# A change to a kernel

A Trainium2 kernel in raw Bass. Each change is traced through the code before it is run; then its result is given, and at the end why.

## The inputs

The reference program's inputs, by name, type and shape:

~~~text
L0_attn_x: float32 [16, 512, 256]
L0_attn_Wqkv: float32 [256, 768]
L0_attn_Wout: float32 [256, 256]
L0_ffn_Wr: float32 [8, 256]
L0_ffn_br: float32 [8]
L0_ffn_Wl1: float32 [8, 256, 1024]
L0_ffn_bl1: float32 [8, 1024]
L0_ffn_Wl2: float32 [8, 512, 256]
L0_ffn_bl2: float32 [8, 256]
L0_ffn_biases_N: float32 [8]
L1_attn_Wq: float32 [256, 256]
L1_attn_bq: float32 [256]
L1_attn_Wk: float32 [256, 256]
L1_attn_bk: float32 [256]
L1_attn_Wv: float32 [256, 256]
L1_attn_bv: float32 [256]
L1_attn_Wo: float32 [256, 256]
L1_attn_bo: float32 [256]
L1_ffn_weight: float32 [256, 256]
~~~

## The kernel

This version passes the check below. Parts that the changes do not touch are left out, as marked.

~~~python
import numpy as np
import concourse.bass as bass
from concourse import mybir
from contextlib import ExitStack
F32 = mybir.dt.float32
F32R = mybir.dt.float32r
BF16 = mybir.dt.bfloat16
I32 = mybir.dt.int32
ALU = mybir.AluOpType
ACT = mybir.ActivationFunctionType
AX = mybir.AxisListType
B, T, D = 16, 512, 256
P = 128
NT = T // P
KC = D // P
H, DH = 16, 16
HG = 4
NG = H // HG
# ... lines 19 to 24 left out
NR = 6
ROWS = NR * DH
AUG = ROWS + 2
# ... lines 28 to 45 left out
def bank_steps(first, width):
    out = []
    for b in range(NT):
        w = width(b)
        per = 512 // w
        out += [(b, h, per, first(b), w) for h in range(0, HG, per)]
# ... lines 52 to 59 left out
def attention(nc, name, x_in, x_out, w_all, w_out, tables, biases, window, scale, consts):
    ident_d, identb_d, masks_d = consts
    if window:
        s_steps = bank_steps(lambda b: max(0, b - 1) * P, lambda b: min(2, b + 1) * P)
        t_steps = bank_steps(lambda b: b * P, lambda b: min(2, NT - b) * P)
    else:
        s_steps = bank_steps(lambda b: 0, lambda b: (b + 1) * P)
        t_steps = bank_steps(lambda b: b * P, lambda b: (NT - b) * P)
    NSG = len(s_steps)
    NS = NSG * NG
    p_width = [w for b, h, per, q0, w in t_steps if h == 0]
    NTAB = tables.shape[0]
    parts_d = nc.dram_tensor(f"{name}_parts_dram", [2, 2, NR, 2, P, T], BF16, kind="Internal").ap()
    nmax_d = nc.dram_tensor(f"{name}_nmax_dram", [2, 2, H, T], BF16, kind="Internal").ap()
    def main_steps(i):
        units = [(g, b) for g in range(NG) for b in range(NT)]
        t_of = {b: [k for k, st in enumerate(t_steps) if st[0] == b] for b in range(NT)}
        def scores(u):
            return [(t_steps[k][2] * t_steps[k][4] + 256, ("T", i, u[0], k)) for k in t_of[u[1]]]
        timed = scores(units[0])
        for n, u in enumerate(units):
            nxt = scores(units[n + 1]) if n + 1 < len(units) else []
            timed += nxt[:1] + [(4 * p_width[u[1]], ("PV", i) + u)] + nxt[1:]
        total, at, out = sum(c for c, _ in timed), 0, []
        for c, st in timed:
            out.append(((at + c / 2) / total, st))
            at += c
        return out
    def turn(i):
        s, m, o = i + 1, i + 2, i - 1
        out = []
        if 0 <= i < B:
            out += [(0.05, ("minus", i, 1, 0)), (0.08, ("minus", i, 1, 1))]
            main = main_steps(i)
            out += main
            done = {st[2]: pos for pos, st in main if st[0] == "PV" and st[3] == NT - 1}
            for g in range(NG):
                out.append((done[g] + 0.001, ("sums", i, g)))
                if g < NG - 1:
                    out.append((done[g] + 0.035, ("flip", i, g)))
            out += [(0.50, ("residual", i))]
            if biases:
                out += [(0.62, ("shift", i))]
        if 0 <= o < B:
            out += [(0.03, ("flip", o, NG - 1)), (0.07, ("back", o, 0)), (0.095, ("back", o, 1)),
                    (0.13, ("out", o, 0)), (0.155, ("out", o, 1))]
        if 0 <= s < B:
            lo, hi = 0.03, 0.97
            out += [(lo + (hi - lo) * (k + 0.5) / NS, ("S", s, k // NSG, k % NSG)) for k in range(NS)]
            out += [(0.01, ("v", s)), (0.53, ("minus", s, 0, 0)), (0.56, ("minus", s, 0, 1))]
        if m == 0:
            out.append((0.0, ("load", m)))
        if 0 <= m + 1 < B:
            out.append((0.25, ("load", m + 1)))
        if 0 <= m < B:
            out += [(0.04, ("stats", m)), (0.10, ("norm", m)), (0.20, ("turn", m, 0)), (0.22, ("turn", m, 1))]
            for a in range(2):
                p = 0.27 + 0.11 * a
                out += [(p, ("project", m, a)), (p + 0.04, ("rope", m, a, 0)), (p + 0.065, ("rope", m, a, 1)),
                        (p + 0.15, ("part", m, a, 0)), (p + 0.21, ("part", m, a, 1)), (p + 0.27, ("store", m, a))]
            out += [(0.70 + 0.04 * g, ("stack", m, g)) for g in range(NG - 1)] + [(1.0, ("stack", m, NG - 1))]
        return out
    order = []
    for i in range(-2, B + 1):
        order += merged([turn(i)])
    bank_use = counted([st for st in order if not (st[0] in ("turn", "out") and st[2])], ("v", "turn", "project", "out"))
    flip_use = counted([st for st in order if st[0] != "minus" or st[3]], ("flip", "back", "minus"))
    ctx = ExitStack()
    with ctx:
        def sb(n, shape, dt=F32):
            return ctx.enter_context(nc.sbuf_tensor(f"{name}_{n}", shape, dt))
        semaphores = []
        def give_back():
            nc.clear_and_free_semaphores(semaphores)
            nc.all_engine_barrier()
        ctx.callback(give_back)
        def sem(n):
            semaphores.append(nc.alloc_semaphore(name=f"{name}_{n}"))
            return semaphores[-1]
        bank = [ctx.enter_context(nc.psum_tensor(f"{name}_bank{i}", [P, 512], F32)) for i in range(8)]
        WB, SB_, TB_, PVB, TRB = bank[0:2], bank[2:4], bank[4:6], bank[6], bank[7]
        wh = sb("wh", [P, KC, 3 * D], F32R)
        wl = sb("wl", [P, KC, 3 * D], F32R)
        wo = sb("wo", [P, KC, D])
# ... lines 144 to 150 stand in the diff
            bob = sb("bob", [P, D])
            boa = sb("boa", [P, D])
        power = sb("power", [P, NT])
        xt = [sb(f"xt{i}", [P, NT, D]) for i in range(2)]
        stats = sb("stats", [P, NT, 6])
        mv = sb("mv", [P, NT, 2])
        ve = sb("ve", [P, NT])
        rstd = sb("rstd", [P, NT])
        lean = sb("lean", [P, NT])
        shift = sb("shift", [P, NT])
        xh = sb("xh", [P, KC, T], F32R)
        xl = sb("xl", [P, KC, T], F32R)
        rt = sb("rt", [P, 4, T])
        qk = sb("qk", [P, 2, 2, T])
        parts = sb("parts", [P, 2, 3, 2, T], BF16)
        qst = [sb(f"qst{i}", [AUG, H, T], BF16) for i in range(2)]
        kst = [sb(f"kst{i}", [AUG, H, T], BF16) for i in range(2)]
        va = [sb(f"va{i}", [P, NT, H, 32]) for i in range(2)]
        nmax = sb("nmax", [P, NT, H])
        nparts = [sb(f"nparts{i}", [P, NT, 2, H // 2], BF16) for i in range(2)]
        nmt = [sb(f"nmt{i}", [H, T], BF16) for i in range(2)]
        pr = [sb(f"pr{b}", [P, HG, p_width[b]]) for b in range(NT)]
        ou = [sb(f"ou{i}", [P, T]) for i in range(2)]
        rec = [sb(f"rec{i}", [P, NT, HG]) for i in range(2)]
        on = sb("on", [P, NT, D])
        ot = sb("ot", [P, KC, T])
        xr = [sb(f"xr{i}", [P, NT, D]) for i in range(2)]
        const_loaded, w_loaded, wh_done, wl_done, fills, bias_step = (
# ... lines 179 to 185 stand in the diff
        if biases:
            bq2, bv2, bo2 = biases
            loads += [(bqk[:, :], bq2), (bob[:, :], bo2.partition_broadcast(P))]
            loads += [(bvc[:, c, 0:1], bv2[c * P:(c + 1) * P].unsqueeze(1)) for c in range(KC)]
        with nc.Block() as block:
            @block.sync
            def _(sp):
                sp.dma_start(w_raw, w_all).then_inc(w_loaded, 16)
                for dst, src in loads:
                    sp.dma_start(dst, src).then_inc(const_loaded, 16)
                sp.wait_ge(const_loaded, 16 * len(loads))
# ... lines 197 to 202 stand in the diff
                for i in range(2):
                    nc.gpsimd.memset(va[i][:, :, :, DH:DH + 1], 1.0).then_inc(fills, 1)
                pool.wait_ge(fills, 4)
            @block.scalar
            def _(act):
                act.wait_ge(w_loaded, 16)
                nc.scalar.copy(wh[:, :, :], w_raw).then_inc(wh_done, 1)
            @block.vector
            def _(dve):
                for i in range(2):
                    nc.vector.memset(kst[i][ROWS:AUG, :, :], 1.0)
                dve.wait_ge(wh_done, 1)
                nc.vector.tensor_tensor(wl[:, :, :], w_raw, wh[:, :, :].bitcast(F32), ALU.subtract)\
                    .then_inc(wl_done, 1)
                dve.wait_ge(wl_done, 1)
                if biases:
                    dve.wait_ge(const_loaded, 16 * len(loads))
                    for c in range(KC):
                        last = nc.vector.tensor_copy(bvc[:, c, 1:P], bvc[:, c, 0:1].broadcast_to([P, P - 1]))
                    last.then_inc(bias_step, 1)
                    dve.wait_ge(bias_step, 2)
                    nc.vector.tensor_tensor(boa[:, :], WB[0][:, 0:D], bob[:, :], ALU.add).then_inc(bias_step, 1)
                    dve.wait_ge(bias_step, 3)
            if biases:
                @block.tensor
                def _(pe):
                    pe.wait_ge(bias_step, 1)
                    for c in range(KC):
                        last = nc.tensor.matmul(WB[0][:, 0:D], bvc[:, c, :], wo[:, c, :], start=(c == 0),
                                                stop=(c == KC - 1))
                    last.then_inc(bias_step, 1)
        x_loaded = [sem(f"x_loaded{i}") for i in range(2)]
        xres_loaded = [sem(f"xres_loaded{i}") for i in range(2)]
        parts_stored = [sem(f"parts_stored{i}") for i in range(2)]
        stack_loaded = [[sem(f"stack_loaded{i}{g}") for g in range(NG)] for i in range(2)]
        nmax_stored = sem("nmax_stored")
        nmax_loaded = [[sem(f"nmax_loaded{i}{half}") for half in range(2)] for i in range(2)]
        y_stored = [sem(f"y_stored{i}") for i in range(2)]
        stats_done = sem("stats_done")
        var_done = sem("var_done")
        ve_done = sem("ve_done")
        rstd_done = sem("rstd_done")
        shift_done = sem("shift_done")
        xn_done = sem("xn_done")
        bank_full = [sem(f"bank_full{n}") for n in range(2)]
        bank_free = [sem(f"bank_free{n}") for n in range(2)]
        xh_done = sem("xh_done")
        xl_done = sem("xl_done")
        qk_rotated = sem("qk_rotated")
        part0_done = sem("part0_done")
        rest1_done = sem("rest1_done")
        part1_done = sem("part1_done")
        part2_done = sem("part2_done")
        s_done = sem("s_done")
        max_done = sem("max_done")
        nhigh_done = sem("nhigh_done")
        nparts_done = sem("nparts_done")
        t_done = sem("t_done")
        exp_done = sem("exp_done")
        pv_done = sem("pv_done")
        pv_copied = sem("pv_copied")
        flip_full = sem("flip_full")
        flip_free = sem("flip_free")
        rec_done = sem("rec_done")
        res_done = sem("res_done")
        block = ctx.enter_context(nc.Block())
        @block.sync
        def _(sp):
            for st in order:
                if st[0] == "load":
                    m = st[1]
                    if m >= 2:
                        sp.wait_ge(bank_full[1], bank_use["turn", m - 2, 0] + 1)
                    sp.dma_start(xt[m % 2][:, :, :], x_in[m].rearrange("(t p) d -> p t d", p=P))\
                        .then_inc(x_loaded[m % 2], 16)
                elif st[0] == "residual":
                    i = st[1]
                    sp.wait_ge(y_stored[i % 2], 16 * (i // 2))
                    sp.dma_start(xr[i % 2][:, :, :], x_in[i].rearrange("(t p) d -> p t d", p=P))\
                        .then_inc(xres_loaded[i % 2], 16)
# ... lines 283 to 290 left out
                elif st[0] == "stack":
# ... lines 292 to 295 left out
                    sp.wait_ge(t_done, max(0, (m - 2) * NS + (g + 1) * NSG))
                    for a, dst in enumerate((qst, kst)):
                        rows = parts_d[m % 2, a].rearrange("r b p n -> (r b p) n").rearrange("(d h) n -> d h n", h=H)
                        sp.dma_start(dst[m % 2][0:ROWS, g * HG:(g + 1) * HG, :], rows[:, g * HG:(g + 1) * HG, :])\
                            .then_inc(stack_loaded[m % 2][g], 16)
                elif st[0] == "minus" and st[3] == 1:
# ... lines 302 to 305 left out
                    sp.dma_start(qst[s % 2][ROWS:AUG, half * H // 2:(half + 1) * H // 2, :],
# ... lines 307 to 316 left out
        def _(pool):
            for st in order:
# ... lines 319 to 329 left out
                elif st[0] == "rope" and st[3] == 1:
                    m, a = st[1:3]
                    at = 2 * m + a
                    pool.wait_ge(bank_free[1], bank_use["project", m, a] + 1)
                    pool.wait_ge(part2_done, max(0, at - 1))
                    nc.gpsimd.tensor_tensor(qk[:, a, 0, :], rt[:, 0, :], rt[:, 1, :], ALU.subtract)
                    nc.gpsimd.tensor_tensor(qk[:, a, 1, :], rt[:, 2, :], rt[:, 3, :], ALU.add).then_inc(qk_rotated, 1)
                elif st[0] == "part":
                    m, a, p = st[1:]
                    at = 2 * m + a
                    if p == 0:
                        pool.wait_ge(part0_done, at + 1)
                        nc.gpsimd.tensor_tensor(qk[:, a], qk[:, a], parts[:, a, 0], ALU.subtract)\
                            .then_inc(rest1_done, 1)
                    else:
                        pool.wait_ge(part1_done, at + 1)
                        nc.gpsimd.tensor_tensor(parts[:, a, 2], qk[:, a], parts[:, a, 1], ALU.subtract)\
                            .then_inc(part2_done, 1)
                elif st[0] == "shift":
                    i = st[1]
                    pool.wait_ge(xres_loaded[i % 2], 16 * (i // 2 + 1))
                    nc.gpsimd.tensor_tensor(xr[i % 2][:, :, :], xr[i % 2][:, :, :],
                                            boa[:, :].unsqueeze(1).broadcast_to([P, NT, D]), ALU.add)\
                        .then_inc(res_done, 1)
        @block.scalar
        def _(act):
            for st in order:
                if st[0] == "norm":
                    m = st[1]
                    act.wait_ge(shift_done, m + 1)
                    for t in range(NT):
                        last = nc.scalar.activation(xt[m % 2][:, t, :], xt[m % 2][:, t, :], ACT.Identity,
                                                    bias=shift[:, t:t + 1], scale=rstd[:, t:t + 1])
# ... lines 363 to 369 left out
                elif st[0] == "part":
                    m, a, p = st[1:]
                    at = 2 * m + a
                    if p == 0:
                        act.wait_ge(qk_rotated, at + 1)
                        act.wait_ge(parts_stored[a], 16 * len(STORED[a]) * m)
                        nc.scalar.copy(parts[:, a, 0], qk[:, a]).then_inc(part0_done, 1)
                    else:
                        act.wait_ge(rest1_done, at + 1)
                        nc.scalar.copy(parts[:, a, 1], qk[:, a]).then_inc(part1_done, 1)
                elif st[0] == "v":
                    s = st[1]
                    act.wait_ge(pv_done, max(0, s - 1) * NG * NT)
                    for n in range(2):
                        act.wait_ge(bank_full[n], bank_use[st] + 1)
                        nc.scalar.copy(va[s % 2][:, 2 * n:2 * n + 2, :, 0:DH],
                                       WB[n][:, :].rearrange("p (t h d) -> p t h d", t=2, h=H))\
                            .then_inc(bank_free[n], 1)
                elif st[0] == "minus" and st[3] == 1:
                    s, half = st[1:3]
                    act.wait_ge(flip_full, flip_use[st] + 1)
                    act.wait_ge(nmax_stored, 16 * max(0, 2 * s + half - 1))
                    nc.scalar.copy(nmt[half][:, :], TRB[0:H, 0:T // 2].bitcast(BF16)).then_inc(flip_free, 1)
                elif st[0] == "T":
                    i, g, k = st[1:]
                    b, h, per, q0, w = t_steps[k]
                    at = i * NS + g * NSG + k
                    act.wait_ge(t_done, at + 1)
                    if h == 0:
                        act.wait_ge(pv_done, max(0, i * NG * NT + (g - 1) * NT + b + 1))
                    nc.scalar.activation(pr[b][:, h:h + per, :],
                                         TB_[at % 2][:, 0:per * w].rearrange("p (h w) -> p h w", h=per),
                                         ACT.Exp, scale=scale).then_inc(exp_done, 1)
                elif st[0] == "sums":
                    i, g = st[1:]
                    at = i * NG + g
                    act.wait_ge(pv_done, i * NG * NT + (g + 1) * NT)
                    if at >= 2:
                        act.wait_ge(flip_full, flip_use["flip", (at - 2) // NG, (at - 2) % NG] + 1)
                    nc.scalar.copy(ou[g % 2][:, :], PVB[:, :]).then_inc(pv_copied, 1)
                elif st[0] == "back":
                    o, c = st[1:]
                    act.wait_ge(flip_full, flip_use[st] + 1)
                    if o:
                        act.wait_ge(bank_full[1], bank_use["out", o - 1, 0] + 1)
                    nc.scalar.copy(ot[:, c, :], TRB[:, :]).then_inc(flip_free, 1)
        @block.vector
        def _(dve):
            for st in order:
                if st[0] == "stats":
                    m = st[1]
                    dve.wait_ge(x_loaded[m % 2], 16 * (m // 2 + 1))
                    for t in range(NT):
                        last = nc.vector.bn_stats(stats[:, t, :], xt[m % 2][:, t, :])
                    last.then_inc(stats_done, 1)
                    dve.wait_ge(stats_done, m + 1)
                    dve.wait_ge(shift_done, m)
                    for t in range(NT):
                        last = nc.vector.bn_aggr(mv[:, t, :], stats[:, t, :])
                    last.then_inc(var_done, 1)
                elif st[0] == "turn":
                    m, c = st[1:]
                    dve.wait_ge(xh_done, KC * m + c + 1)
                    nc.vector.tensor_tensor(xl[:, c, :], WB[c][:, :], xh[:, c, :].bitcast(F32), ALU.subtract)\
                        .then_inc(bank_free[c], 1)
                elif st[0] == "rope":
                    m, a, half = st[1:]
                    ca, sa, cb, sb_ = (0, 1, 0, 1) if NTAB == 2 else range(4 * a, 4 * a + 4)
                    dve.wait_ge(bank_full[half], bank_use["project", m, a] + 1)
                    if half == 0:
                        dve.wait_ge(qk_rotated, 2 * m + a)
                    for n, tb in ((0, ca), (3, sb_)) if half == 0 else ((1, sa), (2, cb)):
                        if biases:
                            last = nc.vector.scalar_tensor_tensor(
                                rt[:, n, :], WB[half][:, :], bqk[:, 2 * a + half:2 * a + half + 1], tab[:, tb, :],
                                ALU.add, ALU.mult)
                        else:
                            last = nc.vector.tensor_tensor(rt[:, n, :], WB[half][:, :], tab[:, tb, :], ALU.mult)
                    last.then_inc(bank_free[half], 1)
                elif st[0] == "S":
                    s, g, n = st[1:]
                    qb, h, per, _, w = s_steps[n]
                    at = s * NS + g * NSG + n
# ... lines 453 to 461 stand in the diff
                    if s:
                        dve.wait_ge(flip_full, flip_use["minus", s - 1, half, 1] + 1)
                    heads = nmax[:, :, half * H // 2:(half + 1) * H // 2]
                    nc.vector.tensor_copy(nparts[half][:, :, 0, :], heads).then_inc(nhigh_done, 1)
                    dve.wait_ge(nhigh_done, 2 * s + half + 1)
                    nc.vector.tensor_tensor(nparts[half][:, :, 1, :], heads, nparts[half][:, :, 0, :], ALU.subtract)\
                        .then_inc(nparts_done, 1)
                elif st[0] == "flip":
                    i, g = st[1:]
                    at = i * NG + g
                    by_head = TRB[:, :].rearrange("p (t j r) -> p t j r", t=NT, j=HG)
                    dve.wait_ge(flip_full, flip_use[st] + 1)
                    nc.vector.reciprocal(rec[g % 2][:, :, :], by_head[:, :, :, DH]).then_inc(rec_done, 1)
                    dve.wait_ge(rec_done, at + 1)
                    if g == 0 and i:
                        dve.wait_ge(flip_full, flip_use["back", i - 1, 1] + 1)
                    nc.vector.tensor_tensor(
                        on[:, :, g * HG * DH:(g + 1) * HG * DH].rearrange("p t (j d) -> p t j d", d=DH),
                        by_head[:, :, :, 0:DH], rec[g % 2][:, :, :].unsqueeze(3).broadcast_to([P, NT, HG, DH]),
                        ALU.mult).then_inc(flip_free, 1)
                elif st[0] == "out":
                    o, n = st[1:]
                    if biases:
                        dve.wait_ge(res_done, o + 1)
                    else:
                        dve.wait_ge(xres_loaded[o % 2], 16 * (o // 2 + 1))
                    dve.wait_ge(bank_full[n], bank_use["out", o, 0] + 1)
                    nc.vector.tensor_tensor(xr[o % 2][:, 2 * n:2 * n + 2, :],
                                            WB[n][:, :].rearrange("p (t d) -> p t d", t=2),
                                            xr[o % 2][:, 2 * n:2 * n + 2, :], ALU.add)\
                        .then_inc(bank_free[n], 1)
        @block.tensor
        def _(pe):
            def product(out, lhs, rhs, n):
                k = 0
                for c in range(KC):
                    for l, r in ((0, 0), (1, 0), (0, 1)):
                        last = nc.tensor.matmul(out, lhs[l](c), rhs[r](c), start=(k == 0), stop=(k == 3 * KC - 1))
                        k += 1
                return last
            def mask_it(out, rhs):
                return nc.tensor.matmul(out, identb[:, :], rhs, start=False, stop=True, skip_group_check=True)
            for st in order:
                if st[0] == "turn":
                    m, c = st[1:]
                    pe.wait_ge(xn_done, m + 1)
                    pe.wait_ge(bank_free[c], bank_use["turn", m, 0])
                    for t in range(NT):
                        last = nc.tensor.transpose(WB[c][:, t * P:(t + 1) * P], xt[m % 2][:, t, c * P:(c + 1) * P],
                                                   ident[:, :])
                    last.then_inc(bank_full[c], 1)
                elif st[0] == "project":
                    m, a = st[1:]
                    for n in range(2):
                        col = (2 * a + n) * P
                        pe.wait_ge(bank_free[n], bank_use[st])
                        if a == 0:
                            pe.wait_ge(bank_free[1], bank_use[st])
                        product(WB[n][:, :], [lambda c: wh[:, c, col:col + P], lambda c: wl[:, c, col:col + P]],
                                [lambda c: xh[:, c, :], lambda c: xl[:, c, :]], T).then_inc(bank_full[n], 1)
                elif st[0] == "v":
                    s = st[1]
                    for n in range(2):
                        pe.wait_ge(bank_free[n], bank_use[st])
                        for t in range(2 * n, 2 * n + 2):
                            last = product(WB[n][:, (t % 2) * D:(t % 2 + 1) * D],
                                           [lambda c: xh[:, c, t * P:(t + 1) * P], lambda c: xl[:, c, t * P:(t + 1) * P]],
                                           [lambda c: wh[:, c, 2 * D:], lambda c: wl[:, c, 2 * D:]], D)
                        last.then_inc(bank_full[n], 1)
                elif st[0] == "S":
                    s, g, n = st[1:]
                    qb, h, per, k0, w = s_steps[n]
                    at = s * NS + g * NSG + n
                    if n == 0:
                        pe.wait_ge(stack_loaded[s % 2][g], 32 * (s // 2 + 1))
                    pe.wait_ge(max_done, max(0, at - 1))
                    out = SB_[at % 2]
# ... lines 539 to 551 stand in the diff
                    pe.wait_ge(flip_free, flip_use[st])
                    for t in range(NT):
                        last = nc.tensor.transpose(TRB[0:H, t * P // 2:(t + 1) * P // 2].bitcast(BF16),
                                                   nparts[half][:, t].rearrange("p r h -> p (r h)"), identb[:, :])
                    last.then_inc(flip_full, 1)
                elif st[0] == "T":
                    i, g, n = st[1:]
                    b, h, per, q0, w = t_steps[n]
                    at = i * NS + g * NSG + n
                    if n == 0 and g in (0, 2):
                        pe.wait_ge(nmax_loaded[i % 2][g // 2], 16 * (i // 2 + 1))
                    pe.wait_ge(exp_done, max(0, at - 1))
                    q, k = qst[i % 2], kst[i % 2]
                    out = TB_[at % 2]
                    for j in range(per):
                        hh = g * HG + h + j
# ... lines 568 to 577 stand in the diff
                        pe.wait_ge(pv_copied, i * NG + g)
                    if (g, b) == (0, 0):
                        for n in range(2):
                            pe.wait_ge(bank_free[n], bank_use["v", i] + 1)
                    n = max(k for k, step in enumerate(t_steps) if step[0] == b)
                    _, _, _, q0, w = t_steps[n]
                    pe.wait_ge(exp_done, i * NS + g * NSG + n + 1)
                    for j in range(HG):
                        last = nc.tensor.matmul(PVB[32 * j:32 * (j + 1), q0:q0 + w], va[i % 2][:, b, g * HG + j, :],
                                                pr[b][:, j, :], start=(b == 0), stop=(b == NT - 1), skip_group_check=True)
                    last.then_inc(pv_done, 1)
                elif st[0] == "flip":
                    i, g = st[1:]
                    pe.wait_ge(pv_copied, i * NG + g + 1)
                    pe.wait_ge(flip_free, flip_use[st])
                    for t in range(NT):
                        last = nc.tensor.transpose(TRB[:, t * P:(t + 1) * P], ou[g % 2][:, t * P:(t + 1) * P], ident[:, :])
                    last.then_inc(flip_full, 1)
                elif st[0] == "back":
                    o, c = st[1:]
                    pe.wait_ge(flip_free, flip_use[st])
                    for t in range(NT):
                        last = nc.tensor.transpose(TRB[:, t * P:(t + 1) * P], on[:, t, c * P:(c + 1) * P], ident[:, :])
                    last.then_inc(flip_full, 1)
                elif st[0] == "out":
                    o, n = st[1:]
                    pe.wait_ge(bank_free[n], bank_use["out", o, 0])
                    if n == 0:
                        pe.wait_ge(flip_free, flip_use["back", o, 1] + 1)
                    for t in range(2 * n, 2 * n + 2):
                        for c in range(KC):
                            last = nc.tensor.matmul(WB[n][:, (t % 2) * D:(t % 2 + 1) * D], ot[:, c, t * P:(t + 1) * P],
                                                    wo[:, c, :], start=(c == 0), stop=(c == KC - 1))
                    last.then_inc(bank_full[n], 1)
TILE = T
REGION = B * T + TILE
TILES = ((2 * B * T + NE * (TILE - 1)) // TILE + 1) // 2 * 2
FC = FF // P
def turns_of_two(fori, step, count):
    step(None, Seq(None, 0))
    step(Seq(None, 0), Seq(None, 1))
    step(Seq(None, 1), Seq(None, 2))
    with fori(1, count // 2 - 1) as pair:
        for c in range(2):
            step(Seq(pair, c), Seq(pair, c + 1))
    step(Seq(None, count - 2), Seq(None, count - 1))
    step(Seq(None, count - 1), None)
def route(nc, x_in, xs, wr_d, br_d, bn_d, below_d, before_d, ident_d, choice):
    gate, place, expert, taken = choice
    ctx = ExitStack()
    with ctx:
        def sb(n, shape, dt=F32):
            return ctx.enter_context(nc.sbuf_tensor(f"r_{n}", shape, dt))
        def sem(n):
            return ctx.enter_context(nc.semaphore(f"r_{n}"))
        bank = [ctx.enter_context(nc.psum_tensor(f"r_bank{i}", [P, 512], F32)) for i in range(8)]
        SCORES, PLACES = bank[4], bank[5]
        ident = sb("ident", [P, P])
        below = sb("below", [P, NE, NE])
        before = sb("before", [P, P], BF16)
        ones = sb("ones", [P, P], BF16)
        numbers = sb("numbers", [P, NE])
        wr = sb("wr", [P, KC, NE])
        wrh = sb("wrh", [P, KC, NE], F32R)
        wrl = sb("wrl", [P, KC, NE], F32R)
        brb = sb("brb", [P, NE])
        bnb = sb("bnb", [P, NE])
        power = sb("power", [P, NT])
        xt = [sb(f"xt{i}", [P, NT, D]) for i in range(2)]
        xn = [sb(f"xn{i}", [P, NT, D]) for i in range(2)]
        stats = sb("stats", [P, NT, 6])
        mv = sb("mv", [P, NT, 2])
        ve = sb("ve", [P, NT])
        rstd = sb("rstd", [P, NT])
        xh = sb("xh", [P, KC, T], F32R)
        xl = sb("xl", [P, KC, T], F32R)
        sc = sb("sc", [P, NT, NE])
        bs = sb("bs", [P, NT, NE])
        ex = sb("ex", [P, NT, NE])
        gt = sb("gt", [P, NT, NE, NE])
# ... lines 658 to 667 left out
        row = [sb(f"row{i}", [P, 2, NT], I32) for i in range(2)]
# ... lines 669 to 686 left out
        with nc.Block() as block:
            @block.sync
            def _(sp):
                loads = ((ident[:, :], ident_d), (below[:, :, :], below_d.partition_broadcast(P)),
# ... lines 691 to 708 left out
        with nc.Block() as block:
# ... lines 710 to 755 left out
            def _(dve):
# ... lines 757 to 762 left out
                def step(s, m):
# ... lines 764 to 775 left out
                    if s:
# ... lines 777 to 782 left out
                        then(nc.vector.tensor_tensor(
                            sc[:, :, :], SCORES[:, 0:NT * NE].rearrange("p (t e) -> p t e", e=NE),
                            brb[:, :].unsqueeze(1).broadcast_to([P, NT, NE]), ALU.add))
                        nc.vector.tensor_tensor(bs[:, :, :], sc[:, :, :],
                                                bnb[:, :].unsqueeze(1).broadcast_to([P, NT, NE]), ALU.add)
                        then(nc.vector.tensor_reduce(red[:, 0, :], sc[:, :, :], AX.X, ALU.max))
# ... lines 789 to 796 left out
                        then(nc.vector.tensor_reduce(rank[:, :, :], gt[:, :, :, :], AX.X, ALU.add))
# ... lines 798 to 803 left out
                        then(nc.vector.tensor_reduce(red[:, 1, :], ex[:, :, :], AX.X, ALU.add))
# ... lines 805 to 810 left out
                        nc.vector.tensor_reduce(who[:, :, :], picked[:, 1], AX.X, ALU.add)
                        then(nc.vector.tensor_reduce(weight[:, :, :], picked[:, 0], AX.X, ALU.add))
                        then(nc.vector.tensor_tensor(red[:, 2, :], weight[:, 0, :], weight[:, 1, :], ALU.add))
                        then(nc.vector.reciprocal(red[:, 3, :], red[:, 2, :]))
                        at = bass.ds(s.index() * NT, NT)
                        nc.vector.tensor_copy(expert[:, :, at], who[:, :, :])
                        then(nc.vector.tensor_tensor(gate[:, :, at], weight[:, :, :],
# ... lines 818 to 831 left out
                    if s:
# ... lines 833 to 838 left out
                        next_(nc.vector.tensor_tensor(
                            pos[:, :, :], PLACES[:, 0:NT * NE].rearrange("p (t e) -> p t e", e=NE),
                            taken[:, :].unsqueeze(1).broadcast_to([P, NT, NE]), ALU.add))
                        nc.vector.tensor_tensor(taken[:, :], PLACES[:, NT * NE:(NT + 1) * NE], taken[:, :], ALU.add)
                        next_(nc.vector.tensor_tensor(picked[:, 2], hot[:, :, :, :], choices(pos[:, :, :]), ALU.mult))
                        next_(nc.vector.tensor_reduce(spot[:, :, :], picked[:, 2], AX.X, ALU.add))
                        next_(nc.vector.tensor_copy(place[:, :, at], spot[:, :, :]))
                        next_(nc.vector.scalar_tensor_tensor(who[:, :, :], who[:, :, :], float(REGION), spot[:, :, :],
                                                             ALU.mult, ALU.add))
# ... lines 848 to 851 left out
            def _(pe):
                def step(s, m):
# ... lines 854 to 864 left out
                    if m:
                        pe.wait_ge(xn_done, m.count(1, 1))
                        pe.wait_ge(xl_done, m.count(KC))
                        for c in range(KC):
                            for t in range(NT):
                                last = nc.tensor.transpose(bank[c][:, t * P:(t + 1) * P],
                                                           xn[m.slot][:, t, c * P:(c + 1) * P], ident[:, :])
# ... lines 872 to 884 left out
def experts(nc, xs, ys, w1_d, b1_d, w2_d, b2_d, starts_d, ident_d, choice, yrow):
    gate, place, expert, taken = choice
    ctx = ExitStack()
    with ctx:
        def sb(n, shape, dt=F32):
            return ctx.enter_context(nc.sbuf_tensor(f"e_{n}", shape, dt))
        def sem(n):
            return ctx.enter_context(nc.semaphore(f"e_{n}"))
        bank = [ctx.enter_context(nc.psum_tensor(f"e_bank{i}", [P, 512], F32)) for i in range(8)]
        AB, BB, YB, TB = bank[0:2], bank[2:4], bank[4:6], bank[6:8]
        NW = KC * 2 * FF + FC * D
        ident = sb("ident", [P, P])
# ... lines 897 to 934 left out
        with ExitStack() as inner:
# ... lines 936 to 954 left out
            at = tmp("at", [P, TILES])
            same = tmp("same", [P, 2, B * NT, NE])
            base = tmp("base", [P, 2, B * NT])
            with nc.Block() as block:
                @block.sync
                def _(sp):
                    sp.dma_start(ident[:, :], ident_d).then_inc(const_loaded, 16)
# ... lines 962 to 969 left out
                def _(dve):
# ... lines 971 to 983 left out
                    then(nc.vector.tensor_reduce(tiles[:, :], many[:, :, :], AX.X, ALU.add))
                    then(nc.vector.tensor_tensor(prod[:, :, :], below, experts_of(tiles[:, :], NE), ALU.mult))
                    then(nc.vector.tensor_reduce(start[:, :], prod[:, :, :], AX.X, ALU.add))
                    then(nc.vector.tensor_tensor(end[:, :], start[:, :], tiles[:, :], ALU.add))
                    then(nc.vector.tensor_scalar(last_[:, :], end[:, NE - 1:NE], -1.0, None, ALU.add))
# ... lines 989 to 991 left out
                    then(nc.vector.tensor_reduce(who[:, :], past[:, :, :], AX.X, ALU.add))
                    then(nc.vector.tensor_scalar(off[:, :], start[:, :], -float(TILE), None, ALU.mult))
                    then(nc.vector.scalar_tensor_tensor(off[:, :], numbers, float(REGION), off[:, :], ALU.mult, ALU.add))
# ... lines 995 to 997 left out
                    then(nc.vector.tensor_reduce(at[:, :], of[:, :, :], AX.X, ALU.add))
                    then(nc.vector.scalar_tensor_tensor(at[:, :], tc[:, :], float(TILE), at[:, :], ALU.mult, ALU.add))
                    nc.vector.tensor_copy(tab[:, 0, :], who[0:1, :])
                    nc.vector.tensor_copy(tab[:, 1, :], at[0:1, :])
                    nc.vector.tensor_copy(rows[:, :], taken[0:1, :]).then_inc(plan_done, 1)
                    for k in range(2):
# ... lines 1004 to 1006 left out
                        then(nc.vector.tensor_reduce(base[:, k], same[:, k], AX.X, ALU.add))
                    then(nc.vector.scalar_tensor_tensor(base[:, :, :], base[:, :, :], float(TILE), place[:, :, :],
                                                        ALU.mult, ALU.add))
                    then(nc.vector.tensor_copy(yrow[:, :, :], base[:, :, :]))
                    dve.wait_ge(plan_done, 1)
        with nc.Block() as block:
# ... lines 1013 to 1081 left out
            def _(dve):
                def outputs(s):
                    dve.wait_ge(y_stored, s.count(16))
                    for n in range(2):
                        dve.wait_ge(y_projected, s.count(2, n + 1))
                        nc.vector.tensor_tensor(yt[:, 2 * n:2 * n + 2, :],
                                                YB[n][:, :].rearrange("p (t d) -> p t d", t=2),
                                                b2[s.slot][:, :].unsqueeze(1).broadcast_to([P, 2, D]), ALU.add)\
                            .then_inc(y_done, 1)
                def step(s, m):
                    fresh(dve)
                    for f in range(FC):
                        if s:
                            dve.wait_ge(silu_done, s.count(FC, f + 1))
                            dve.wait_ge(b_loaded[s.slot], s.slot_count(32))
                            nc.vector.scalar_tensor_tensor(
                                gf[f % 2][:, :], BB[f % 2][:, :], b1[s.slot][:, FC + f:FC + f + 1],
                                sa[f % 2][:, :], ALU.add, ALU.mult).then_inc(gf_done, 1)
# ... lines 1100 to 1112 left out
            def _(pe):
# ... lines 1114 to 1139 left out
                def step(s, m):
                    fresh(pe)
                    for f in range(FC):
# ... lines 1143 to 1147 left out
                        if m and f == 0:
                            pe.wait_ge(x_loaded, m.count(16, 16))
                            pe.wait_ge(xl_done, m.count(KC))
                            for c in range(KC):
                                for t in range(NT):
                                    last = nc.tensor.transpose(TB[c][:, t * P:(t + 1) * P],
                                                               xg[:, t, c * P:(c + 1) * P], ident[:, :])
# ... lines 1155 to 1160 left out
def combine(nc, x_in, x_out, ys, gate, yrow):
    ctx = ExitStack()
    with ctx:
        def sb(n, shape, dt=F32):
            return ctx.enter_context(nc.sbuf_tensor(f"c_{n}", shape, dt))
# ... lines 1166 to 1169 left out
        row = [sb(f"row{i}", [P, 2, NT], I32) for i in range(2)]
# ... lines 1171 to 1177 left out
        with nc.Block() as block:
# ... lines 1179 to 1211 left out
            def _(dve):
                def step(s, m):
# ... lines 1214 to 1217 left out
                    if s:
# ... lines 1219 to 1221 left out
                        for k, done in enumerate((first_added, x_done)):
                            for t in range(NT):
                                last = nc.vector.scalar_tensor_tensor(
                                    x[:, t, :], yg[s.slot][:, k, t, :], gate[:, k, bass.ds(s.index() * NT + t, 1)],
                                    x[:, t, :], ALU.mult, ALU.add)
# ... lines 1227 to 1231 left out
def ternary(nc, x_in, x_out, w_d, ident_d):
    ctx = ExitStack()
    with ctx:
        def sb(n, shape, dt=F32):
            return ctx.enter_context(nc.sbuf_tensor(f"t_{n}", shape, dt))
        def sem(n):
            return ctx.enter_context(nc.semaphore(f"t_{n}"))
        bank = [ctx.enter_context(nc.psum_tensor(f"t_bank{i}", [P, 512], F32)) for i in range(8)]
        ident = sb("ident", [P, P])
# ... lines 1241 to 1246 left out
        scale = sb("scale", [P, 1])
# ... lines 1248 to 1269 left out
        with nc.Block() as block:
            @block.sync
            def _(sp):
                sp.dma_start(ident[:, :], ident_d).then_inc(const_loaded, 16)
# ... lines 1274 to 1280 left out
            def _(dve):
# ... lines 1282 to 1284 left out
                nc.vector.tensor_reduce(rowsum[:, :], w[:, :, :], AX.XY, ALU.add, apply_absolute_value=True)\
                    .then_inc(absum, 1)
                dve.wait_ge(total, 1)
                nc.vector.tensor_scalar(scale[:, :], bank[0][:, 0:1], 1.0 / (D * D), EPS, ALU.mult, ALU.max)\
                    .then_inc(setup, 1)
                dve.wait_ge(setup, 1)
                nc.vector.reciprocal(inverse[:, :], scale[:, :]).then_inc(setup, 1)
# ... lines 1292 to 1295 left out
                nc.vector.tensor_scalar(q2[:, :, :], q[:, :, :], magic, None, ALU.add).then_inc(setup, 1)
# ... lines 1297 to 1301 left out
        with nc.Block() as block:
# ... lines 1303 to 1342 left out
            def _(dve):
                def step(s, m):
# ... lines 1345 to 1356 left out
                    if s:
                        dve.wait_ge(y_stored[s.slot], (s + -2).slot_count(16))
                        for n in range(2):
                            dve.wait_ge(projected, s.count(2, n + 1))
                            last = nc.vector.scalar_tensor_tensor(
                                yt[s.slot][:, 2 * n:2 * n + 2, :],
                                bank[4 + 2 * s.slot + n][:, :].rearrange("p (t d) -> p t d", t=2),
                                scale[:, :], xt[s.slot][:, 2 * n:2 * n + 2, :], ALU.mult, ALU.add)
# ... lines 1365 to 1378 left out
            def _(pe):
                def step(s, m):
# ... lines 1381 to 1393 left out
                    if m:
                        pe.wait_ge(xn_done, m.count(1, 1))
                        pe.wait_ge(xl_done, m.count(KC))
                        for c in range(KC):
                            for t in range(NT):
                                last = nc.tensor.transpose(bank[c][:, t * P:(t + 1) * P],
                                                           xn[m.slot][:, t, c * P:(c + 1) * P], ident[:, :])
# ... lines 1401 to 1423 left out
    before = np.where(c > r, 0.0, MASKED)
# ... lines 1425 to 1429 left out
def kernel(**inputs):
# ... lines 1431 to 1436 left out
    def padded_out(w):
        out = np.zeros((NG, HG, 32, D), np.float32)
        out[:, :, :DH] = w.reshape(NG, HG, DH, D)
# ... lines 1440 to 1445 left out
    arrays = {
# ... lines 1447 to 1450 left out
        "ident": np.eye(P, dtype=np.float32), "identb": np.eye(P).astype(mybir.dt.np(BF16)), "masks": masks(),
# ... lines 1452 to 1468 left out
    consts = (d["ident"], d["identb"], d["masks"])
# ... lines 1470 to 1472 left out
    with ExitStack() as ctx:
# ... lines 1474 to 1478 left out
        route(nc, x1, xs, d["wr"], d["br"], d["bn"], d["below"], d["before"], d["ident"], choice)
        experts(nc, xs, ys, d["we1"], d["be1"], d["we2"], d["be2"], d["starts"], d["ident"], choice, yrow)
# ... lines 1481 to 1483 left out
    ternary(nc, x3, out, d["wt"], d["ident"])
    r = run_bass_kernel_spmd(nc, [{f"in_{k}": v for k, v in arrays.items()}], core_ids=[0])
    return r.results[0]["out"]
~~~

## The check

Each version is built for the chip and then run in the instruction-level simulator with its race detector on. The run must end, and the outputs must be finite and agree with the reference within bounds. A version can fail by a data race, a semaphore race, a deadlock, NaN or inf, wrong values, a read of memory that it has not written, or a refusal by the build. The simulator fills memory that was never written with NaN and refuses most reads of bytes that still belong to an earlier tile.

## Change 1, to the kernel above

~~~diff
--- before.py
+++ after.py
@@ -144,7 +144,9 @@
         tab = sb("tab", [P, NTAB, T])
         ident = sb("ident", [P, P])
         identb = sb("identb", [P, P], BF16)
-        mask = sb("mask", [P, 4, 512], BF16)
+        mask = sb("mask", [P, 2, 512], BF16)
+        smask = sb("smask", [P, 512], BF16)
+        junk = sb("junk", [P, 2, 512], BF16)
         if biases:
             bqk = sb("bqk", [P, 4])
             bvc = sb("bvc", [P, KC, P])
@@ -179,7 +181,8 @@
             sem(n) for n in ("const_loaded", "w_loaded", "wh_done", "wl_done", "fills", "bias_step"))
         w_raw = rt[:, :, :].rearrange("p n t -> p (n t)")[:, 0:KC * 3 * D].rearrange("p (c n) -> p c n", c=KC)
         loads = [(tab[:, :, :], tables.rearrange("n p t -> p n t")),
-                 (ident[:, :], ident_d), (identb[:, :], identb_d), (mask[:, :, :], masks_d)]
+                 (ident[:, :], ident_d), (identb[:, :], identb_d), (mask[:, :, :], masks_d[:, 2:4, :]),
+                 (smask[:, T - 2 * P if window else T - P:T], masks_d[:, 0 if window else 1, 0:2 * P if window else P])]
         for h in range(H):
             loads.append((wo[(h % 8) * DH:(h % 8 + 1) * DH, h // 8, :],
                           w_out[(h % HG) * 32:(h % HG) * 32 + DH, h // HG, :]))
@@ -197,6 +200,8 @@
             @block.gpsimd
             def _(pool):
                 nc.gpsimd.memset(power[:, :], -0.5)
+                if not window:
+                    nc.gpsimd.memset(smask[:, 0:T - P], 0.0)
                 for i in range(2):
                     nc.gpsimd.memset(va[i][:, :, :, :], 0.0).then_inc(fills, 1)
                 pool.wait_ge(fills, 2)
@@ -453,9 +458,12 @@
                     dve.wait_ge(s_done, at + 1)
                     if g in (0, 2) and n == 0:
                         dve.wait_ge(nparts_done, max(0, 2 * s + g // 2 - 1))
-                    nc.vector.tensor_reduce(nmax[:, qb, g * HG + h:g * HG + h + per],
-                                            SB_[at % 2][:, 0:per * w].rearrange("p (h w) -> p h w", h=per),
-                                            AX.X, ALU.max, negate=True).then_inc(max_done, 1)
+                    for j in range(per):
+                        hh = g * HG + h + j
+                        last = nc.vector.tensor_tensor_reduce(
+                            junk[:, at % 2, j * w:(j + 1) * w], SB_[at % 2][:, j * w:(j + 1) * w], smask[:, T - w:T], scale=-1.0, scalar=3e38,
+                            op0=ALU.add, op1=ALU.min, accum_out=nmax[:, qb, hh:hh + 1])
+                    last.then_inc(max_done, 1)
                 elif st[0] == "minus" and st[3] == 0:
                     s, half = st[1:3]
                     dve.wait_ge(max_done, s * NS + (half + 1) * (NS // 2))
@@ -539,13 +547,9 @@
                     q, k = qst[s % 2], kst[s % 2]
                     for j in range(per):
                         hh = g * HG + h + j
-                        nc.tensor.matmul(out[:, j * w:(j + 1) * w], q[0:ROWS, hh, qb * P:(qb + 1) * P],
-                                         k[0:ROWS, hh, k0:k0 + w], start=(j == 0), stop=False, skip_group_check=True)
-                    if window:
-                        mask_it(out[:, 0:per * w], mask[:, 0 if w > P else 1, :]).then_inc(s_done, 1)
-                    else:
-                        mask_it(out[:, 0:per * w].rearrange("p (h w) -> p h w", h=per)[:, :, w - P:],
-                                mask[:, 1, 0:per * P].rearrange("p (h w) -> p h w", h=per)).then_inc(s_done, 1)
+                        last = nc.tensor.matmul(out[:, j * w:(j + 1) * w], q[0:ROWS, hh, qb * P:(qb + 1) * P],
+                                                k[0:ROWS, hh, k0:k0 + w], start=True, stop=True)
+                    last.then_inc(s_done, 1)
                 elif st[0] == "minus" and st[3] == 1:
                     s, half = st[1:3]
                     pe.wait_ge(nparts_done, 2 * s + half + 1)
@@ -568,10 +572,10 @@
                         nc.tensor.matmul(out[:, j * w:(j + 1) * w], k[0:AUG, hh, b * P:(b + 1) * P],
                                          q[0:AUG, hh, q0:q0 + w], start=(j == 0), stop=False, skip_group_check=True)
                     if window:
-                        mask_it(out[:, 0:per * w], mask[:, 2 if w > P else 3, :]).then_inc(t_done, 1)
+                        mask_it(out[:, 0:per * w], mask[:, 0 if w > P else 1, :]).then_inc(t_done, 1)
                     else:
                         mask_it(out[:, 0:per * w].rearrange("p (h w) -> p h w", h=per)[:, :, 0:P],
-                                mask[:, 3, 0:per * P].rearrange("p (h w) -> p h w", h=per)).then_inc(t_done, 1)
+                                mask[:, 1, 0:per * P].rearrange("p (h w) -> p h w", h=per)).then_inc(t_done, 1)
                 elif st[0] == "PV":
                     i, g, b = st[1:]
                     if b == 0:
~~~

### Trace

1. Hunks in order.
 - Tiles: `mask` shrinks to [P, 2, 512]; `smask` [P, 512] and `junk` [P, 2, 512] are new, all BF16.
 - `loads`: `mask` takes planes 2 and 3 of `masks_d`; one DMA is added, writing part of `smask`.
 - Pool setup: a memset of `smask[:, 0:T - P]` when `window` is false.
 - DVE "S": one `tensor_reduce` becomes `per` calls of `tensor_tensor_reduce`, touching SB_, `smask`, `junk`, `nmax`, `max_done`.
 - PE "S": the mask matmul goes; each head's matmul is its own group, and the last increments `s_done`.
 - PE "T": mask indices 2 and 3 become 0 and 1.

2. Space. `mask` was 4096 bytes per partition; the three tiles now take 2048 + 1024 + 2048 = 5120, so growth is 1024. The worst case uses NTAB = 8, biases and no window.
 - wh, wl, wo: 14336. tab: 16384. ident, identb: 768. Running 31488.
 - New masks and junk: 5120, giving 36608. Bias tiles: 16 + 3072, giving 39696.
 - power 16, xt 8192, stats 96, mv 32, and four 16-byte tiles: 48096.
 - xh, xl 8192; rt 8192; qk 8192; parts 12288: 84960.
 - qst and kst 65536: 150496. va 16384: 166880. nmax 256, nparts 256, nmt 2048: 169440.
 - pr: (512 + 384 + 256 + 128) * 16 = 20480: 189920. ou 4096, rec 128, on 4096, ot 4096, xr 8192: 210528.
 The Trainium skill's SBUF page gives about 208 KiB usable. That leaves about 2300. Padding of the handful of 16-byte tiles costs about 100 bytes. Whether the `choice` tiles are alive around `attention` is in left-out lines; gate, place, expert and yrow at 512 bytes each would still fit if they were. The sum fits on the printed figures.

3. Who writes `smask` before DVE reads it? With a window, the DMA writes columns 256 to 511 from plane 0, columns 0:256. The widths are w = 128 for qb = 0 and w = 256 for qb = 1 to 3, so reads cover `smask[:, 384:512]` or `[:, 256:512]`. Columns 0 to 255 stay unwritten and unread. Without a window, DMA writes 384:512 and Pool writes 0:384; the widest read, w = 512 at qb = 3, covers 0:512. All bytes read are written, and the two writers are disjoint.

4. Is that setup complete before the main block? SP waits `const_loaded` for `16 * len(loads)`, and the added load is counted by `len`. The new memset has no increment. It sits ahead of the `va` memsets on Pool, and Pool waits `fills` 2 and then 4. Each Q7 core does its shares in order, and an instruction completes only when all eight cores finish, so completion of a later fill implies every core has passed the earlier memset. The block's end then comes before the new block. That ordering holds without relying on the eight cores being mutually ordered.

5. Are the mask values the right ones? The old window code for w = 256 added `mask[:, 0, :]` over two heads of 256, so the first 256 columns are one head: previous block, then own block (k0 = (b - 1) * P). For w = 128 at qb = 0, the new code reads the second half of that head, the own-block triangle. The old code used plane 1, the same triangle by role. Without a window, the old code masked only columns w - P to w of each head with plane 1; `smask[:, T - w:T]` ends in plane 1's first 128 columns and has zeros before it. For w = 384 the operand is columns 128:512: 256 zeros, then the triangle. The body of `masks()` is mostly left out; use of the planes by the old code implies this layout.

6. Does the reduction give minus the row maximum? Per element it is (score + mask) * -1, folded by min from 3e38. The minimum of negated values is the negated maximum, matching the removed `ALU.max, negate=True`. 3e38 is below the fp32 maximum. Adding the mask on DVE in fp32 differs from PE accumulation by rounding at most, and this value is only a stabiliser used consistently by numerator and denominator. The Trainium skill does not say how this builder call orders scale and initial value; this reading is the one its operands suggest. `junk` in BF16 is never read, and min is not a low-precision sum.

7. Operand legality. in0 is PSUM fp32, in1 is SBUF bf16, output is SBUF bf16, accumulator output is SBUF fp32 [P, 1]. The Trainium skill's PSUM page permits at most one tensor input from PSUM on VectorE; there is exactly one. With one SBUF tensor input, the two-SBUF-input hang condition does not arise. Slices match: j * w to (j + 1) * w is w wide, and `smask` T - w to T is w wide. per * w is 512, 512, 384 or 512, so it stays in a 512-element bank.

8. Is `junk` overwritten without order? Step at = 0 writes slot 0, at = 1 slot 1, at = 2 slot 0. PE at step 2 waits `max_done >= 1`, so it starts after DVE's step 0. DVE at step 2 waits `s_done >= 3`. Thus the slot 0 writes are ordered through PE. The same holds at 100: PE waits 99, covering step 98. The last step has the same form. Within one step the heads write disjoint columns.

9. `nmax` accesses: each call writes its own column hh. Only the last call increments `max_done`, and DVE is strict FIFO, its one pipeline finishing instructions in order. "minus" waits `max_done` at `s * NS + (half + 1) * (NS // 2)`, still one increment per step. Before g = 0 or 2, n = 0 overwrites a half, the wait on `nparts_done` remains: s = 0, g = 0 waits 0; s = 1, g = 0 waits 1; s = 1, g = 2 waits 2. A half's old contents have been read by then. The counts are unchanged.

10. PSUM bits in "S". Four heads at qb = 0 each use start=True and stop=True in one bank. Each start clears the bank's bits but not data, and each single matmul overwrites its own columns. No group accumulates later, so a cleared bit on an earlier head costs nothing. Every group is closed before the next opens, so dropping `skip_group_check` leaves nothing overlapping. `last` is the final matmul and matmuls complete in order, so `s_done` covers all heads. DVE reads bank at % 2 while PE fills the other; reuse waits on `max_done`.

11. "T": planes 2 and 3 now sit at 0 and 1. For window w = 256 the index is 0, otherwise 1; without a window it is 1, with `0:per * P`, at most 512. No printed "S" line uses `mask` any more. `identb` is still used by mask_it and the nmax transposes.

12. Weighing. No wait lost its increment, every byte read is written, and masks and signs agree. The riskiest access is the repeated `junk[:, at % 2, ...]` write, closed by `pe.wait_ge(max_done, max(0, at - 1))` followed by `dve.wait_ge(s_done, at + 1)`. Remaining doubt lies in the reduction call's exact semantics and the roughly 2300 spare bytes. The forecast is that the version passes.

Verdict before the run: it passes the check (chance of passing: 84 in 100).

### Result

The version passed the check. It also gave the right result on a Trainium2 chip.

## Why change 1 passed

A near version failed with a data race:

~~~text
RaceCondition: Single-core race (core 0)
WRITE(a0_junk) without proper synchronization with prior op WRITE(a0_junk) which is DVE instruction #30, but this WRITE is only synchronized with DVE instructions through #25.
[cut]
~~~

From that version to this one:

~~~diff
--- before.py
+++ after.py
@@ -147,5 +147,5 @@
         mask = sb("mask", [P, 2, 512], BF16)
         smask = sb("smask", [P, 512], BF16)
-        junk = sb("junk", [P, 512], BF16)
+        junk = sb("junk", [P, 2, 512], BF16)
         if biases:
             bqk = sb("bqk", [P, 4])
@@ -462,5 +462,5 @@
                         hh = g * HG + h + j
                         last = nc.vector.tensor_tensor_reduce(
-                            junk[:, 0:w], SB_[at % 2][:, j * w:(j + 1) * w], smask[:, T - w:T], scale=-1.0, scalar=3e38,
+                            junk[:, at % 2, j * w:(j + 1) * w], SB_[at % 2][:, j * w:(j + 1) * w], smask[:, T - w:T], scale=-1.0, scalar=3e38,
                             op0=ALU.add, op1=ALU.min, accum_out=nmax[:, qb, hh:hh + 1])
                     last.then_inc(max_done, 1)
~~~

The easiest place to break is the discarded output `junk`. Every head of every "S" step writes it on DVE, and no wait stands between the calls of one step. Adjacent steps are not ordered by PE either: for step at, `pe.wait_ge(max_done, max(0, at - 1))` covers only steps up to at - 2.

Two parts of one line keep it right. `j * w:(j + 1) * w` gives the heads of a step disjoint columns. `at % 2` gives adjacent steps different slots. A slot is reused at step at only after PE waited for `max_done` at - 1, which step at - 2's last call satisfies, and DVE then waits `s_done` at + 1.

The near version wrote `junk[:, 0:w]` for every head and every step. Its message reports a WRITE of `a0_junk` against an earlier WRITE, DVE #30, with order known only through #25. It does not name the later write. The pair is likely two heads of one step or two adjacent steps; the changed line removes both kinds.

The deciding rule, that overlapping writes on DVE need a wait or an explicit drain between them, comes from the message. The Trainium skill's VectorE page measures stale same-engine reads, not writes to bytes nobody reads, so harm from the near version on a chip is not run.

The trace in hindsight. The forecast was right. Step 8 decided it: two slots for adjacent steps, disjoint columns within a step, and the PE wait covering step at - 2. Recounted: 210528 bytes in step 2 with about 2300 left, and the waits 0, 1 and 2 in step 9.

Step 2 rested on left-out lines for the `choice` tiles, step 5 on the unprinted body of `masks()`, and step 6 on a guess at the call's order of scale and start value. The pass settles that the tiles fit and that the reduction and mask layout give values within bounds; the right result on the chip agrees for the values.

To carry over. When one DVE reduction is split into several calls that each must write a throwaway output, check that output for overlap both between calls of one step and between steps that the existing waits do not order, even if nothing reads it.
